# A change to a kernel

A Trainium2 kernel in raw Bass. Each change is traced through the code before it is run; then its result is given, and at the end why.

## The inputs

From the reference program:

~~~python
kernel_name = 'mk_gnn_resnorm_d4_gnn_r64_0a89d3'
~~~

The reference program's inputs, by name, type and shape:

~~~text
x: float32 [100000, 48]
src: int32 [25000]
dst: int32 [25000]
edge_attr_40: float32 [25000, 40]
edge_attr_48: float32 [25000, 48]
edge_weight: float32 [25000]
node_type_119: int32 [100000]
node_vec: float32 [100000]
L0_gnn_eps: float32 [1]
L1_gnn_W: float32 [48, 48]
L1_gnn_b: float32 [48]
L2_gnn_W: float32 [48, 48]
L2_gnn_b: float32 [48]
L3_gnn_W1: float32 [48, 40]
L3_gnn_b1: float32 [48]
L3_gnn_W2: float32 [48, 48]
L3_gnn_b2: float32 [48]
L3_gnn_emb: float32 [119, 32]
L3_gnn_adaptW: float32 [32, 32]
L3_gnn_gamma: float32 [48]
L3_gnn_beta: float32 [48]
~~~

## The kernel

This version passes the check below. Parts that the changes do not touch are left out, as marked.

~~~python
from contextlib import ExitStack, contextmanager
import concourse.bass as bass
from concourse import mybir
P = 128
D = 48
N = 100000
CN = 784
NP = P * CN
E = 25000
CE = 196
EP = P * CE
R = 28
H = 14
NBLK = CE // R
# ... lines 15 to 20 stand in the diff
EW = 91
Z = 120
G = 32
# ... lines 24 to 35 left out
    def __init__(self, sem, step=1):
        self.sem, self.step, self.n, self.turn = sem, step, 0, 0
    def add(self):
        self.n += self.step
        return self.step
    def up(self, times=1):
        self.n += self.step * times
        return self.now()
    def now(self):
        return self.turn + self.n
def sort_turns():
    now, turns = 0, []
# ... lines 48 to 53 left out
        now = (now + min(m, 8)) % 2
    return turns, now
@contextmanager
def loop(eng, times, per):
    with eng.Fori(0, times) as i:
        before = {c: c.n for c in per}
        for c, k in per.items():
            c.turn = i * (k * c.step)
        yield i
        for c, k in per.items():
            assert c.n - before[c] == k * c.step, (c.sem, c.n - before[c], k * c.step)
            c.turn = 0
    for c, k in per.items():
        c.n = before[c] + times * k * c.step
def bass_gnn(nc, A, OUT):
    ALU, ACT, X = mybir.AluOpType, mybir.ActivationFunctionType, mybir.AxisListType.X
    ctx = ExitStack()
    with ctx:
        def sb(name, shape, dt=F32):
            return ctx.enter_context(nc.sbuf_tensor(name, shape, dt))
        def ps(name):
            return ctx.enter_context(nc.psum_tensor(name, [P, 512], F32))
        def sem(name):
            return ctx.enter_context(nc.semaphore(name))
# ... lines 78 to 85 stand in the diff
        H2 = dram("h2_by_src", [EP, D])
        SRC_D = dram("src_by_dst", [EP + 2], I32)
        DST_D = dram("dst_by_dst", [EP + 2], I32)
        EW_D = dram("ew_by_dst", [EP])
# ... lines 90 to 92 left out
        def blk(table, k, w=D):
            return table.rearrange("(p c) d -> p c d", p=P)[:, bass.ds(k * R, R), 0:w]
        MG = sb("MG", [P, 1 + CE, D])
        M = MG[:, 1:1 + CE, :]
        XS = sb("XS", [P, CE, D])
        GX = sb("GX", [P, CE, RW - D])
        ring = sb("ring", [P, 2, H, RW])
        idx = sb("idx", [P, 2, H], I32)
        sumb = sb("sumb", [P, 2, D * (H + 1)])
        din = sb("din", [P, 2, R * XW])
        du = sb("du", [P, 2, R, D])
        sq = sb("sq", [P, 2, R, D])
# ... lines 105 to 111 stand in the diff
        c2s = sb("c2s", [P, 1])
        srs = sb("srs", [P, 2, R])
        deg = sb("deg", [P, CN])
        srcI = sb("srcI", [P, CE], I32)
# ... lines 116 to 129 left out
        t0 = sb("t0", [P, CE])
# ... lines 131 to 133 left out
        ident = sb("ident", [P, P])
# ... lines 135 to 138 left out
        w1b = sb("w1b", [97, 96])
# ... lines 140 to 145 left out
        c2e = sb("c2e", [P, 1])
# ... lines 147 to 150 left out
        eps2 = sb("eps2", [P, 1])
        rbc = sb("rbc", [P, D])
# ... lines 153 to 158 stand in the diff
        gflat = GX[:, :, :].rearrange("p c w -> p (c w)")
        iota = gflat[:, 0:CN // 2].bitcast(I16)
        ohc = gflat[:, 400:400 + 2 * CN].bitcast(BF16).rearrange("p (h c) -> p h c", h=4)
        ohp = gflat[:, 2000:2000 + 2 * P].bitcast(BF16).rearrange("p (h c) -> p h c", h=4)
        colf = gflat[:, 2300:2300 + CE]
        parf = gflat[:, 2500:2500 + CE]
# ... lines 165 to 171 stand in the diff
        zbs = du[:, :, :, :].rearrange("p h c d -> p (h c d)")[:, 1700:1700 + CE // 2].bitcast(BF16)
        zbd = du[:, :, :, :].rearrange("p h c d -> p (h c d)")[:, 1800:1800 + CE // 2].bitcast(BF16)
        pos = gflat[:, 7000:7000 + SORT_C].bitcast(I32)
        aez = gflat[0:G, 6800:6800 + Z]
# ... lines 176 to 195 left out
        psT = [ps("psT0"), ps("psT1")]
        psA, psB, psC, psG = ps("psA"), ps("psB"), ps("psC"), ps("psG")
        psO = [ps("psO0"), ps("psO1"), psA, psB, psC, psG]
        S = {n: sem(n) for n in (
# ... lines 200 to 205 left out
            "centered", "squared", "var_ready", "std_ready",
            "fill0", "fill1", "ring_free", "kept", "scanned", "xs_free", "sc0", "sc1", "stage_free",
            "rows_ready", "rows_new", "idx_ready", "s_done",
            "h_ready", "trans", "hT_ready", "mm", "mm_used", "ask_act", "act_done", "ask_pe", "pe_done",
# ... lines 210 to 216 stand in the diff
        def views(*names):
            return [Count(S[n], 16 if n in FROM_DMA else 1) for n in names]
        block = ctx.enter_context(nc.Block())
        @block.sync
        def _(sp):
            consts, edges, ea48, look = views("consts", "edges", "ea48", "look")
            for to, of in ((dstI[:, :], A["dst"][1:EP + 1]), (t0[:, :].bitcast(I32), A["dst"][2:EP + 2])):
                sp.dma_start(to, of.rearrange("(p c) -> p c", p=P)).then_inc(look.sem, look.add())
            for to, name in ((ident[:], "ident"), (iota, "iota"), (iotaz[:], "iotaz"), (identb[:], "identb"),
# ... lines 226 to 231 stand in the diff
            def sort_edges():
                g_ld, g_sorted, g_rows, g_ea, g_st = views("g_ld", "g_sorted", "g_rows", "g_ea", "g_st")
                sp.dma_start(vb[0:SORT_P, :].bitcast(I32), A["dst"][1:EP + 1].rearrange("(p c) -> p c", p=SORT_P)
# ... lines 235 to 239 left out
                sp.dma_start(srcI[:, :], SRT[1:EP + 1].rearrange("(p c) -> p c", p=P)).then_inc(g_ld.sem, g_ld.add())
# ... lines 241 to 255 left out
                for table, name in ((SRC_D, "src"), (DST_D, "dst")):
                    for at in (0, EP + 1):
                        sp.dma_start(table[at:at + 1], A[name][at:at + 1]).then_inc(g_st.sem, g_st.add())
# ... lines 259 to 276 left out
            ld, st = views("ld0", "ld1"), views("st0", "st1")
# ... lines 278 to 282 left out
            def xa_store(h, k):
                sp.wait_ge(col_ready.sem, col_ready.up())
                sp.dma_start(blk(XA, k, XW).rearrange("p c d -> p (c d)"), din[:, h, :]
                    ).then_inc(st[h].sem, st[h].add())
            xa_load(0, 0)
            xa_load(1, 1)
            with loop(sp, DBLK // 2 - 1, {xld[0]: 1, xld[1]: 1, st[0]: 1, st[1]: 1, col_ready: 2}) as i:
                for h in range(2):
                    xa_store(h, 2 * i + h)
                for h in range(2):
                    sp.wait_ge(st[h].sem, st[h].now())
# ... lines 294 to 296 left out
            for h in range(2):
                sp.wait_ge(st[h].sem, st[h].now())
# ... lines 299 to 306 left out
            in_free, out_ready = views("in_free", "out_ready")
            def load(h, k, table, w):
                sp.wait_ge(in_free.sem, in_free.up())
                sp.dma_start(din[:, h, 0:R * w], blk(table, k, w).rearrange("p c d -> p (c d)")
                    ).then_inc(ld[h].sem, ld[h].add())
# ... lines 312 to 318 stand in the diff
                for h in range(2):
                    load(h, h, table, w)
                with loop(sp, DBLK // 2 - 1, {ld[0]: 1, ld[1]: 1, in_free: 2, out_ready: 2,
                                              st[0]: len(tables), st[1]: len(tables)}) as i:
                    for h in range(2):
                        load(h, 2 * i + 2 + h, table, w)
                    for h in range(2):
                        store(h, 2 * i + h, tables)
                for h in range(2):
                    store(h, DBLK - 2 + h, tables)
# ... lines 329 to 336 stand in the diff
                with loop(sp, NBLK, {mld[0]: 2, mld[1]: 2, mld[2]: 2, mld[3]: 1, mfree: R // 4}) as i:
                    for g in range(R // 4):
                        sp.wait_ge(mfree.sem, mfree.up())
                        sp.dma_start(eaT[g], of[:, bass.ds(i * (R // 4) + g, 1), :].rearrange("a g w -> a (g w)")
# ... lines 341 to 355 left out
            with loop(sp, NBLK, {rec_ready: 1, rec_st: 1}) as i:
                cols = bass.ds(i * R, R)
                sp.wait_ge(rec_ready.sem, rec_ready.up())
                sp.dma_start(recv[:, cols, 0:D], M[:, cols, :]).then_inc(rec_st.sem, rec_st.add())
# ... lines 360 to 365 left out
        def _(pool):
            fill, sc = views("fill0", "fill1"), views("sc0", "sc1")
            ring_free, rows_ready = views("ring_free", "rows_ready")
            idx_ready, short_done, edges, rec_st = views("idx_ready", "short_done", "edges", "rec_st")
            last_row = pool.to_reg(NP - 1)
            last_edge = pool.to_reg(EP - 1)
            def gather_turn(table, w, of, c, **skip):
                h = c % 2
                pool.wait_ge(ring_free.sem, ring_free.up())
                for t in range(H):
                    pool.indirect_dma_start(
                        ring[:, h, t, 0:w], None, table,
                        bass.IndirectOffsetOnAxis(ap=of[:, c * H + t:c * H + t + 1], axis=0), **skip
                            ).then_inc(fill[h].sem, fill[h].add())
            def gather(table, w, of, first=0, **skip):
                for c in range(first, CE // H):
                    gather_turn(table, w, of, c, **skip)
                for h in range(2):
                    pool.wait_ge(fill[h].sem, fill[h].now())
            rb_st, (ring_read,) = views("rb_st0", "rb_st1"), views("ring_read")
            def ring_used(h):
                pool.wait_ge(ring_read.sem, ring_read.up())
                pool.wait_ge(rb_st[h].sem, rb_st[h].up())
            def gather_records(of):
                for c in range(CE // H):
                    if c >= 2:
                        ring_used(c % 2)
                    gather_turn(REC, RW, of, c)
            def gather_x2(of):
                for c in range(2):
# ... lines 396 to 409 stand in the diff
                            pool.sem_inc(S["stage_free"], 1)
                pool.wait_ge(sc[1].sem, sc[1].now())
                pool.sem_inc(S["stage_free"], 1)
                pool.sem_inc(S["s_done"], 1)
            def sort_edges():
                g_own, g_fill, g_free = views("g_pool", "g_fill", "g_free")
                pool.wait_ge(S["g_places"], 1)
                with loop(pool, CE // H, {g_own: 1, g_fill: H, g_free: 1}) as c:
                    nc.gpsimd.tensor_copy(idx[:, 0, :], srcI[:, bass.ds(c * H, H)]).then_inc(g_own.sem, g_own.add())
                    pool.wait_ge(g_own.sem, g_own.now())
                    pool.sem_inc(S["pool_turns"], 1)
                    for t in range(H):
                        pool.indirect_dma_start(
                            ring[:, 0, t, 0:EW], None, A["erec"],
                            bass.IndirectOffsetOnAxis(ap=idx[:, 0, t:t + 1], axis=0)).then_inc(g_fill.sem, g_fill.add())
# ... lines 425 to 432 left out
            gather(A["xaux"], XW, srcI)
            pool.wait_ge(S["xa_done"], 1)
# ... lines 435 to 442 stand in the diff
            pool.wait_ge(idx_ready.sem, idx_ready.up())
            gather_records(dstI)
            gather_x2(srcI)
            pool.wait_ge(S["h2_st"], 16 * NBLK)
# ... lines 447 to 451 left out
        def _(act):
            own, = views("act")
            fill = views("fill0", "fill1")
            spread, returned = views("spread", "returned")
            centered, var_ready, xs_free, rows_new, stage_free, scanned = views(
# ... lines 457 to 463 stand in the diff
                nc.scalar.activation(terms[:, h, :, 0:1],
                                     MG[:, bass.ds(c * H, 1), :].rearrange("p c d -> p d c"), ACT.Copy
                                     ).then_inc(spread.sem, spread.add())
# ... lines 467 to 482 stand in the diff
                                     sums[:, h, :, 1:H + 1].rearrange("p d c -> p c d"), ACT.Copy
                                     ).then_inc(returned.sem, returned.add())
                act.wait_ge(returned.sem, returned.now())
            def take(h, uses):
                act.wait_ge(fill[h].sem, fill[h].up(H))
                for to, of in uses:
                    nc.scalar.activation(to, of, ACT.Copy).then_inc(own.sem, own.add())
                act.wait_ge(own.sem, own.now())
                act.sem_inc(S["ring_free"], 1)
                act.sem_inc(S["kept"], 1)
            def squares(units):
                for h, u in units:
                    act.wait_ge(centered.sem, centered.up())
                    nc.scalar.activation(sq[:, h, :, :], u, ACT.Square).then_inc(S["squared"], 1)
            def roots(units, scale=1.0 / D):
                for h, u in units:
                    act.wait_ge(var_ready.sem, var_ready.up())
                    nc.scalar.activation(std[:, h, :], var[:, h, :], ACT.Sqrt, bias=lneps[:, 0:1],
                                         scale=scale).then_inc(S["std_ready"], 1)
# ... lines 502 to 512 stand in the diff
                for h in range(2):
                    act.wait_ge(stage_free.sem, stage_free.up())
                    nc.scalar.activation(stage[:, h, :, :], of[:, bass.ds((2 * i + h) * H, H), :], ACT.Copy
                                         ).then_inc(S["rows_ready"], 1)
            def function(of, what=ACT.Sqrt):
                act.wait_ge(ask.sem, ask.up())
                nc.scalar.activation(of, of, what).then_inc(S["act_done"], 1)
# ... lines 520 to 525 left out
            def degrees(k):
                for h in range(2):
                    act.wait_ge(xld[h].sem, xld[h].up())
                    rows_of, cols = din[:, h, :].rearrange("p (c w) -> p c w", w=XW), bass.ds((k + h) * R, R)
                    nc.scalar.activation(rows_of[:, :, D + 2], cum[:, cols], ACT.Copy).then_inc(own.sem, own.add())
                    nc.scalar.activation(rows_of[:, :, D + 3], deg[:, cols], ACT.Copy).then_inc(own.sem, own.add())
# ... lines 532 to 546 left out
            with loop(act, NBLK, {own: 10, fill[0]: H, fill[1]: H, xs_free: 2, centered: PER, var_ready: PER}) as i:
                for h in range(2):
# ... lines 549 to 551 left out
                    take(h, [(XS[:, cols, :], ring[:, h, :, 0:D]),
                             (nv[:, cols], ring[:, h, :, D]),
                             (zd[:, cols], ring[:, h, :, D + 1].bitcast(I32)),
                             (place[:, cols], ring[:, h, :, D + 2]),
                             (dg[:, cols], ring[:, h, :, D + 3])])
# ... lines 557 to 575 stand in the diff
            mt, = views("mlp_t")
            mfree = S["mlp_free"]
            def one_hots():
# ... lines 579 to 585 stand in the diff
                    nc.scalar.activation(h1T[0:D, :], psA[0:D, :], ACT.Silu, bias=bm1[:, 0:1]).then_inc(S["mlp_a"], 1)
                    if not (last and g == R // 4 - 1):
# ... lines 588 to 597 stand in the diff
            function(t1[:, :])
            def update():
                evacuate()
# ... lines 601 to 605 left out
            update()
            to_stage(XS, 4)
# ... lines 608 to 613 stand in the diff
            def dense_pair():
                squares(pair)
                for h in range(2):
                    act.wait_ge(var_ready.sem, var_ready.up())
# ... lines 618 to 622 left out
                    act.sem_inc(S["std_ready"], 1)
                norm(pair)
            def records(c, h):
                cols = bass.ds(c * H, H)
                act.wait_ge(fill[h].sem, fill[h].up(H))
                act.dma_start(by_src[:, cols, :], ring[:, h, :, :]).then_inc(rb_st[h].sem, rb_st[h].add())
                nc.scalar.activation(nv[:, cols], ring[:, h, :, 2 * D], ACT.Copy).then_inc(own.sem, own.add())
                nc.scalar.activation(put4[:, cols], ring[:, h, :, PLACE], ACT.Copy).then_inc(own.sem, own.add())
                act.wait_ge(own.sem, own.now())
                act.sem_inc(S["ring_free"], 1)
# ... lines 633 to 635 left out
            act.wait_ge(S["by_src"], 1)
# ... lines 637 to 652 left out
                act.sem_inc(S["ring_free"], 1)
# ... lines 654 to 661 left out
            for i in range(NBLK):
                evacuate()
                cols = bass.ds(i * R, R)
                act.wait_ge(h2_ready.sem, h2_ready.up())
                act.dma_start(h2_rows[:, cols, :], M[:, cols, :]).then_inc(h2_st.sem, h2_st.add())
# ... lines 667 to 677 left out
            act.wait_ge(h2_st.sem, h2_st.now())
            def terms_of(c, h, last=False):
                act.wait_ge(ring_read.sem, ring_read.up())
                refill(h)
                act.sem_inc(S["ring_free"], 1)
                unit = [(h, du[:, h, 0:H, :])]
                act.wait_ge(centered.sem, centered.up())
                nc.scalar.activation(sq[:, h, 0:H, :], du[:, h, 0:H, :], ACT.Square).then_inc(S["squared"], 1)
                before(c, h)
                act.wait_ge(var_ready.sem, var_ready.up())
                nc.scalar.activation(std[:, h, 0:H], var[:, h, 0:H], ACT.Sqrt, bias=lneps[:, 0:1],
                                     scale=1.0 / D).then_inc(S["std_ready"], 1)
# ... lines 690 to 696 stand in the diff
                for h in range(2):
                    terms_of(2 * i + h, h)
# ... lines 699 to 704 left out
            with loop(act, NBLK, {stage_free: 2, rows_new: 1, centered: 2, var_ready: 2}) as i:
                norm([(0, su[:, :, :])])
                norm([(0, su[:, :, :])])
                to_stage(XS, i)
        @block.tensor
        def _(pe):
# ... lines 711 to 717 stand in the diff
                T.transpose(psG[0:D + 1, 0:P], tail[:, :], ident[:, :]).then_inc(S["pe_done"], 1)
# ... lines 719 to 733 stand in the diff
                for k in range(4 * len(blocks)):
                    g = k % 4
                    pe.wait_ge(hT_ready.sem, hT_ready.up())
                    used = mm_used.up()
                    if k < 2:
                        pe.wait_ge(mm_used.sem, used)
# ... lines 740 to 746 stand in the diff
                        turn(k + 2)
            def sort_edges():
                g_ask, g_rows, g_copied = views("g_ask", "g_rows", "g_copied")
                for n in sort_turns()[0]:
                    pe.wait_ge(g_ask.sem, g_ask.up())
                    for h in range(2):
                        last = T.transpose(psT[0][:, h * P:(h + 1) * P], (vb, va)[n][:, h * P:(h + 1) * P], ident[:, :])
                    last.then_inc(S["g_turned"], 1)
# ... lines 755 to 767 left out
            T.matmul(psG[0:G, 0:Z], adT, embT, start=True, stop=True).then_inc(S["pe_done"], 1)
            pe.wait_ge(ask.sem, ask.up())
            T.matmul(psG[0:Z, 0:Z], embT, aez, start=True, stop=True).then_inc(S["pe_done"], 1)
# ... lines 771 to 773 left out
            def count_edges(g, start, stop):
                pe.wait_ge(hot.sem, hot.up())
                for c in range(2):
                    last = T.matmul((psA, psB)[c][:, 0:CN // 2], ohp[:, g, :],
                                    ohc[:, g, c * (CN // 2):(c + 1) * (CN // 2)],
                                    start=start, stop=stop, skip_group_check=True)
                last.then_inc(S["counted"], 1)
# ... lines 781 to 789 left out
            for n in sort_turns()[0]:
                pe.wait_ge(ask.sem, ask.up())
                for h in range(2):
                    last = T.transpose(psT[0][:, h * P:(h + 1) * P], (vb, va)[n][:, h * P:(h + 1) * P], ident[:, :])
                last.then_inc(S["pe_done"], 1)
            flip()
            flip_back(0)
            for h in range(2):
# ... lines 798 to 804 stand in the diff
                pe.wait_ge(hots.sem, hots.up())
                pe.sem_inc(S["pe_turns"], 1)
                for j in range(4):
                    last = T.transpose(psO[0][0:Z, 0:256].bitcast(BF16)[:, j * P:(j + 1) * P],
                                       ohs[:, OH[g], j, :], identb[:, :])
                last.then_inc(S["mlp_t"], 1)
            def factors(last_block=False):
                for g in range(R // 4):
# ... lines 813 to 816 left out
                    for j in range(4):
                        for part in range(3):
                            last = T.matmul(bank[:, j * Z:(j + 1) * Z], zT[:, j * P:(j + 1) * P], logit[:, part, :],
                                            start=part == 0, stop=part == 2)
                    last.then_inc(S["mlp_o"], 1)
                    pe.wait_ge(mld[g % 4].sem, mld[g % 4].up())
                    pe.sem_inc(S["pe_turns"], 1)
                    T.matmul(psA[0:D, :], wm1[:, :], eaT[g], start=True, stop=True).then_inc(S["mlp_t"], 1)
# ... lines 825 to 827 left out
                    for j in range(4):
                        last = T.matmul((psG, psT[1], psG, psT[1], psG, psT[1], psT[0])[g][:, j * D:(j + 1) * D],
                                        h1T[:, j * P:(j + 1) * P], wm2[:, :], start=True, stop=True)
                    last.then_inc(S["mlp_g"], 1)
# ... lines 832 to 853 left out
        def _(dve):
            V = nc.vector
            own, = views("dve")
            def one(instruction):
                instruction.then_inc(own.sem, own.add())
                dve.wait_ge(own.sem, own.now())
            def along(t, w=D):
                return t.unsqueeze(2).broadcast_to([P, t.shape[1], w])
# ... lines 862 to 864 left out
            ld, st, xld = views("ld0", "ld1"), views("st0", "st1"), views("xa_ld0", "xa_ld1")
            squared, std_ready, kept, mm, counted = views("squared", "std_ready", "kept", "mm", "counted")
            mm_used, spread, returned = views("mm_used", "spread", "returned")
            fill = views("fill0", "fill1")
# ... lines 869 to 871 left out
            def ask_pe():
                dve.sem_inc(S["ask_pe"], 1)
# ... lines 874 to 884 stand in the diff
            one(V.scalar_tensor_tensor(rbc[:, :], mu[:, 0, 0:1].broadcast_to([P, D]), -1.0 / D, rows[:, 0, :],
                                       ALU.mult, ALU.add))
            dve.sem_inc(S["init"], 1)
            dve.sem_inc(mm_used.sem, mm_used.up(2))
            dve.sem_inc(S["in_free"], 2)
# ... lines 890 to 901 left out
                def one(instruction):
                    instruction.then_inc(own.sem, own.add())
                    dve.wait_ge(own.sem, own.now())
# ... lines 905 to 1042 left out
            def summed(h, parts=3):
                dve.wait_ge(spread.sem, spread.up(parts))
                scan(h).then_inc(S["scanned"], 1)
# ... lines 1046 to 1083 left out
            def norm(units, factor=None, free=False, stores=False, keep=None):
                for h, x, u, out in units:
                    V.tensor_reduce(mu[:, h, :], x, X, ALU.add).then_inc(own.sem, own.add())
                dve.wait_ge(own.sem, own.now())
                for h, x, u, out in units:
                    V.scalar_tensor_tensor(u, along(mu[:, h, :]), -1.0 / D, x, ALU.mult, ALU.add
                                           ).then_inc(S["centered"], 1)
                for h, x, u, out in units:
                    dve.wait_ge(squared.sem, squared.up())
                    if free:
                        dve.sem_inc(S["in_free"], 1)
                    V.tensor_reduce(var[:, h, :], sq[:, h, :, :], X, ALU.add).then_inc(S["var_ready"], 1)
                for h, x, u, out in units:
                    dve.wait_ge(std_ready.sem, std_ready.up())
                    V.reciprocal(srs[:, h, :], std[:, h, :]).then_inc(own.sem, own.add())
                    if keep:
                        V.tensor_copy(keep(h), var[:, h, :]).then_inc(own.sem, own.add())
                dve.wait_ge(own.sem, own.now())
                for h, x, u, out in units:
                    if stores:
                        dve.wait_ge(st[h].sem, st[h].now())
                    if factor is None:
                        V.tensor_tensor(out, u, along(srs[:, h, :]), ALU.mult).then_inc(own.sem, own.add())
                    else:
                        V.scalar_tensor_tensor(out, u, factor, along(srs[:, h, :]), ALU.mult, ALU.mult
                                               ).then_inc(own.sem, own.add())
                dve.wait_ge(own.sem, own.now())
            NORM1, NORM2 = 3, 6
            DU = [du[:, h, :, :] for h in range(2)]
            DO = [do[:, h, :, :] for h in range(2)]
            pair = [(h, DU[h], DU[h], DO[h]) for h in range(2)]
            def wide(h, w):
                return din[:, h, 0:R * w].rearrange("p (c w) -> p c w", w=w)[:, :, 0:D]
            one(V.memset(t0[:, :], 1.0))
# ... lines 1118 to 1144 stand in the diff
                    n = 4 if g == 3 else 8
                    dve.wait_ge(mm.sem, mm.up())
                    V.scalar_tensor_tensor(DU[h][:, 8 * g:8 * g + n, :],
                                           psO[(4 * h + g) % 6][:, 0:n * D].rearrange("p (c d) -> p c d", d=D), 0.0,
                                           x(g, n), ALU.max, ALU.add).then_inc(mm_used.sem, mm_used.add())
            with loop(dve, NBLK, {own: 2 * NORM2, mm: 16, mm_used: 16, ld[0]: 2, ld[1]: 2, st[0]: 2, st[1]: 2,
                                  squared: PER, std_ready: PER}) as i:
# ... lines 1152 to 1158 stand in the diff
                    for h in range(2):
                        st[h].n += 16
                    dve.sem_inc(S["out_ready"], 2)
            for h in range(2):
                dve.wait_ge(st[h].sem, st[h].now())
# ... lines 1164 to 1169 stand in the diff
            ask_act()
            one(V.scalar_tensor_tensor(t1[:, :], t1[:, :], 1.0, t0[:, :], ALU.add, ALU.mult))
# ... lines 1172 to 1174 left out
            mo, mg = views("mlp_o", "mlp_g")
# ... lines 1176 to 1181 left out
            def factors(i, last=False):
                for g in range(R // 4):
# ... lines 1184 to 1190 stand in the diff
                        "p (c z) -> p c z", z=Z), ohd[:, OH[g], :, :], ALU.mult))
                    one(V.tensor_reduce(lg[:, :], prod, X, ALU.add))
                    dve.wait_ge(mg.sem, mg.up())
                    one(V.tensor_tensor(gsum, (psG, psT[1], psG, psT[1], psG, psT[1], psT[0])[g][:, 0:4 * D].rearrange(
# ... lines 1195 to 1202 stand in the diff
            carries(False)
            one(V.tensor_scalar(t0[:, :], cnt[:, :], 1.0, None, ALU.max))
# ... lines 1205 to 1212 left out
            with loop(dve, NBLK, {own: 2 + 1 + NORM1, mm: 4, mm_used: 4, squared: 1, std_ready: 1}) as i:
# ... lines 1214 to 1220 left out
                dve.sem_inc(S["rows_new"], 1)
# ... lines 1222 to 1259 left out
            dve.sem_inc(S["by_src"], 1)
            def dense_pair():
                for h in range(2):
                    dve.wait_ge(ld[h].sem, ld[h].up())
                    V.tensor_tensor(DU[h], wide(h, D), down(rbc[:, :]), ALU.add).then_inc(S["centered"], 1)
                for h in range(2):
                    dve.wait_ge(squared.sem, squared.up())
                    dve.sem_inc(S["in_free"], 1)
                    V.tensor_reduce(var[:, h, :], sq[:, h, :, :], X, ALU.add).then_inc(S["var_ready"], 1)
                for h in range(2):
                    dve.wait_ge(std_ready.sem, std_ready.up())
# ... lines 1271 to 1273 left out
                for h in range(2):
                    V.tensor_tensor(DU[h], DU[h], along(srs[:, h, :]), ALU.mult).then_inc(own.sem, own.add())
                    one(V.tensor_tensor(sr2[:, h, :], sr2[:, h, :], std[:, h, :], ALU.mult))
                for h in range(2):
                    dve.wait_ge(st[h].sem, st[h].now())
# ... lines 1279 to 1281 left out
                for h in range(2):
                    V.scalar_tensor_tensor(DU[h], DO[h], 1.0, DU[h], ALU.add, ALU.mult).then_inc(own.sem, own.add())
                dve.wait_ge(own.sem, own.now())
                for h in range(2):
                    V.tensor_tensor(DU[h], DU[h], down(rows[:, 2, :]), ALU.add).then_inc(own.sem, own.add())
# ... lines 1287 to 1290 left out
                dve.sem_inc(S["out_ready"], 2)
            def records(h):
                dve.wait_ge(fill[h].sem, fill[h].up(H))
                V.tensor_tensor(terms[:, h, :, 1:H + 1].rearrange("p d c -> p c d"), ring[:, h, :, 0:D],
# ... lines 1295 to 1301 stand in the diff
            PAIR = 4 + 4 + 2 + 2 + 2 + NORM2
            record_turn = {fill[0]: H, fill[1]: H, spread: 4, ring_read: 2}
            with loop(dve, REC_PAIRS, {own: PAIR, **record_turn, **pair_turn}) as i:
# ... lines 1305 to 1310 left out
            dve.wait_ge(returned.sem, returned.up(2 * NBLK))
# ... lines 1312 to 1315 left out
            with loop(dve, NBLK, {own: 3, mm: 4, mm_used: 4}) as i:
# ... lines 1317 to 1327 left out
                dve.sem_inc(S["h2_ready"], 1)
# ... lines 1329 to 1340 left out
                V.tensor_tensor(u, ring[:, h, :, 0:D], back[:, h, :, 0:D], ALU.add).then_inc(S["ring_read"], 1)
# ... lines 1342 to 1346 left out
                V.tensor_reduce(var[:, h, 0:H], q, X, ALU.add).then_inc(S["var_ready"], 1)
# ... lines 1348 to 1379 left out
                dve.sem_inc(S["rows_new"], 1)
def kernel(**inputs):
# ... lines 1382 to 1400 left out
    xaux = np.zeros((NP, XW), f32)
# ... lines 1402 to 1414 left out
        now = (place >> (m - 8)) & 1 if m < 15 else 0
# ... lines 1416 to 1442 left out
~~~

## The check

Each version is built for the chip and then run in the instruction-level simulator with its race detector on. The run must end, and the outputs must be finite and agree with the reference within bounds. A version can fail by a data race, a semaphore race, a deadlock, NaN or inf, wrong values, a read of memory that it has not written, or a refusal by the build. The simulator fills memory that was never written with NaN and refuses most reads of bytes that still belong to an earlier tile.

## Change 1, to the kernel above

~~~diff
--- before.py
+++ after.py
@@ -15,6 +15,7 @@
 DBLK = CN // R
 PER = DBLK // NBLK
 XW = 52
+YW = D + 1
 RW = 99
 DIS, PLACE = D + 49, D + 50
 A_DIM = 40
@@ -78,8 +79,8 @@
         def dram(name, shape, dt=F32):
             return nc.dram_tensor(name, shape, dt, kind="Internal").ap()
         XA = dram("xa_table", [NP, XW])
-        X1 = dram("x1_table", [NP, D])
-        Y1 = dram("y1_table", [NP, D])
+        X1 = dram("x1_table", [NP, YW])
+        Y1 = dram("x1_with_degree", [NP, YW])
         X2 = dram("x2_table", [NP, D])
         REC = dram("edge_records", [EP, RW])
         RECB = dram("records_by_src", [EP, RW])
@@ -105,7 +106,8 @@
         do = sb("do", [P, 2, R, D])
         sub = sb("sub", [P, 2, D * (H + 1)])
         mask = sb("mask", [P, D, H + 1], BF16)
-        hT = sb("hT", [97, 2, 512])
+        hT = sb("hT", [98, 2, 512])
+        w1c = sb("w1c", [98, 96])
         mu = sb("mu", [P, 2, R])
         var = sb("var", [P, 2, R])
         std = sb("std", [P, 2, R])
@@ -153,6 +155,7 @@
         zero1 = sb("zero1", [P, 1])
         flag = sb("flag", [1, 2], I32)
         stage = sumb[:, :, 0:H * D].rearrange("p h (c d) -> p h c d", d=D)
+        stage1 = sumb[:, :, 0:H * YW].rearrange("p h (c d) -> p h c d", d=YW)
         sums = sumb[:, :, :].rearrange("p h (d c) -> p h d c", d=D)
         su = sub[:, :, :].rearrange("p h w -> p (h w)")[:, 0:R * D].rearrange("p (c d) -> p c d", d=D)
         terms = sub[:, :, :].rearrange("p h (d c) -> p h d c", d=D)
@@ -165,7 +168,7 @@
         tmpf = gflat[:, 2700:2700 + CE]
         embT = gflat[0:G, 6000:6000 + Z]
         adT = gflat[0:G, 6200:6200 + G]
-        dy = gflat[:, 3000:3000 + 2 * R * D].rearrange("p (h c d) -> p h c d", h=2, d=D)
+        do1 = gflat[:, 3000:3000 + 2 * R * YW].rearrange("p (h c d) -> p h c d", h=2, d=YW)
         OH = (0, 1, 0, 1, 0, 1, 2)
         ohs, ohd = (t[:, :, :, :].rearrange("p h c d -> p (h c d)")[:, 0:3 * 2 * Z].bitcast(BF16).rearrange(
             "p (k c z) -> p k c z", k=3, z=Z) for t in (du, sq))
@@ -210,7 +213,7 @@
             "mlp_ld0", "mlp_ld1", "mlp_ld2", "mlp_ld3", "mlp_free", "hots", "mlp_t", "mlp_a", "mlp_o", "mlp_g",
             "mlp_used",
             "rec_ready", "rec_st", "srt_ready", "srt_st", "srt_ld",
-            "rb_st0", "rb_st1", "rb_ld0", "rb_ld1", "ring_read", "h2_ready", "h2_st", "by_src")}
+            "rb_st0", "rb_st1", "rb_ld0", "rb_ld1", "ring_read", "h2_ready", "h2_st", "by_src", "w1c")}
         FROM_DMA = ("look", "g_ld", "g_fill", "g_st", "consts", "edges", "ea48", "xa_ld0", "xa_ld1", "ld0", "ld1",
                     "st0", "st1", "fill0", "fill1", "sc0", "sc1", "mlp_ld0", "mlp_ld1", "mlp_ld2", "mlp_ld3", "rec_st",
                     "srt_st", "srt_ld", "rb_st0", "rb_st1", "rb_ld0", "rb_ld1", "h2_st")
@@ -226,6 +229,10 @@
                              (w1b[:], "w1b"), (w2b[:], "w2b"), (wm1[:], "wm1"), (bm1[:], "bm1"), (wm2[:], "wm2"),
                              (embT, "embT"), (adT, "adT"), (psgn[:], "psgn"), (pos, "pos")):
                 sp.dma_start(to, A[name]).then_inc(consts.sem, consts.add())
+            sp.wait_ge(S["w1c"], 1)
+            for at, of in ((0, 0), (D + 1, D)):
+                sp.dma_start(w1c[at:at + D, :], A["w1b"][of:of + D, :]).then_inc(consts.sem, consts.add())
+            sp.dma_start(w1c[2 * D + 1:2 * D + 2, :], A["w1b"][2 * D:2 * D + 1, :]).then_inc(consts.sem, consts.add())
             for j, name in enumerate(("b2", "gamma", "beta")):
                 sp.dma_start(rows[:, j, :], A[name].broadcast_to([P, D])).then_inc(consts.sem, consts.add())
             sp.dma_start(c2e[:, :], A["eps"].broadcast_to([P, 1])).then_inc(consts.sem, consts.add())
@@ -312,7 +319,7 @@
             def store(h, k, tables):
                 sp.wait_ge(out_ready.sem, out_ready.up())
                 for buf, table in tables:
-                    sp.dma_start(blk(table, k), buf[:, h, :, :]).then_inc(st[h].sem, st[h].add())
+                    sp.dma_start(blk(table, k, buf.shape[3]), buf[:, h, :, :]).then_inc(st[h].sem, st[h].add())
             def dense(table, w, tables, before=None):
                 if before:
                     before()
@@ -329,8 +336,8 @@
                 for h in range(2):
                     sp.wait_ge(st[h].sem, st[h].now())
                 sp.sem_inc(S["short_done"], 1)
-            dense(A["xaux"], XW, [(do, X1), (dy, Y1)])
-            dense(X1, D, [(do, X2)])
+            dense(A["xaux"], XW, [(do1, X1), (do1, Y1)])
+            dense(X1, YW, [(do, X2)])
             mld, (mfree,) = views("mlp_ld0", "mlp_ld1", "mlp_ld2", "mlp_ld3"), views("mlp_free")
             def edge_features(of):
                 before = [m.n for m in mld + [mfree]]
@@ -396,14 +403,14 @@
                     ring_used(c)
                     gather_turn(X2, D, of, c)
                 gather(X2, D, of, first=2)
-            def scatter(table):
+            def scatter(table, rows_of=stage):
                 for c in range(CE // H):
                     h = c % 2
                     pool.wait_ge(rows_ready.sem, rows_ready.up())
                     for t in range(H):
                         pool.indirect_dma_start(
                             table, bass.IndirectOffsetOnAxis(ap=put[:, c * H + t:c * H + t + 1], axis=0),
-                            stage[:, h, t, :], None, bounds_check=last_row, oob_is_err=False
+                            rows_of[:, h, t, :], None, bounds_check=last_row, oob_is_err=False
                                 ).then_inc(sc[h].sem, sc[h].add())
                         if t == H // 2 and c:
                             pool.wait_ge(sc[1 - h].sem, sc[1 - h].now())
@@ -435,8 +442,9 @@
             gather(XA, XW, dstI)
             pool.wait_ge(idx_ready.sem, idx_ready.up())
             pool.wait_ge(short_done.sem, short_done.up())
-            scatter(Y1)
-            gather(Y1, D, srcI)
+            scatter(Y1, stage1)
+            gather(Y1, YW, srcI)
+            ring_read.n = CE // H
             pool.wait_ge(short_done.sem, short_done.up())
             scatter(X2)
             pool.wait_ge(rec_st.sem, rec_st.up(1 + NBLK))
@@ -457,7 +465,7 @@
                 "centered", "var_ready", "xs_free", "rows_new", "stage_free", "scanned")
             trans, ask = views("trans", "ask_act")
             act.wait_ge(S["init"], 1)
-            act.wait_ge(S["consts"], 16 * 17)
+            act.wait_ge(S["consts"], 16 * 20)
             act.sem_inc(S["ring_free"], 2)
             act.sem_inc(S["stage_free"], 2)
             def before(c, h):
@@ -467,16 +475,6 @@
                 nc.scalar.activation(mask[:, :, 1:H + 1],
                                      cont[:, bass.ds(c * H, H)].unsqueeze(1).broadcast_to([P, D, H]),
                                      ACT.Copy).then_inc(spread.sem, spread.add())
-            def take_terms(c, h, uses=()):
-                act.wait_ge(fill[h].sem, fill[h].up(H))
-                for to, of in uses:
-                    nc.scalar.activation(to, of, ACT.Copy).then_inc(own.sem, own.add())
-                nc.scalar.activation(terms[:, h, :, 1:H + 1], ring[:, h, :, 0:D].rearrange("p c d -> p d c"), ACT.Copy
-                                     ).then_inc(spread.sem, spread.add())
-                act.wait_ge(own.sem, own.now())
-                act.wait_ge(spread.sem, spread.now())
-                act.sem_inc(S["ring_free"], 1)
-                before(c, h)
             def give_back(c, h):
                 act.wait_ge(scanned.sem, scanned.up())
                 nc.scalar.activation(M[:, bass.ds(c * H, H), :],
@@ -502,11 +500,11 @@
             def norm(units, scale=1.0 / D):
                 squares(units)
                 roots(units, scale)
-            def evacuate(groups=range(4)):
+            def evacuate(groups=range(4), tall=96):
                 for g in groups:
                     w = 256 if g == 3 else 512
                     act.wait_ge(trans.sem, trans.up())
-                    nc.scalar.activation(hT[0:96, g % 2, 0:w], psT[g % 2][0:96, 0:w], ACT.Copy
+                    nc.scalar.activation(hT[0:tall, g % 2, 0:w], psT[g % 2][0:tall, 0:w], ACT.Copy
                                          ).then_inc(S["hT_ready"], 1)
             def to_stage(of, i):
                 act.wait_ge(rows_new.sem, rows_new.up())
@@ -557,19 +555,28 @@
             function(t0[:, :])
             with loop(act, NBLK, {centered: 1, var_ready: 1}) as i:
                 norm([(0, su[:, :, :])])
+            def to_stage1(i):
+                act.wait_ge(rows_new.sem, rows_new.up())
+                for h in range(2):
+                    cols = bass.ds((2 * i + h) * H, H)
+                    act.wait_ge(stage_free.sem, stage_free.up())
+                    nc.scalar.activation(stage1[:, h, :, 0:D], XS[:, cols, :], ACT.Copy).then_inc(own.sem, own.add())
+                    nc.scalar.activation(stage1[:, h, :, D], t0[:, cols], ACT.Copy).then_inc(own.sem, own.add())
+                    act.wait_ge(own.sem, own.now())
+                    act.sem_inc(S["rows_ready"], 1)
             def short1(i, last=False):
-                to_stage(M, i)
+                to_stage1(i)
                 for q in range(PER // 2):
                     ahead = not (last and q == PER // 2 - 1)
-                    evacuate()
+                    evacuate(tall=97)
                     if ahead:
-                        evacuate((0, 1))
+                        evacuate((0, 1), 97)
                     squares(pair)
                     if ahead:
-                        evacuate((2, 3))
+                        evacuate((2, 3), 97)
                     roots(pair)
-            evacuate()
-            with loop(act, NBLK - 1, {stage_free: 2, rows_new: 1, centered: PER, var_ready: PER, trans: 4 * PER}) as i:
+            evacuate(tall=97)
+            with loop(act, NBLK - 1, {own: 4, stage_free: 2, rows_new: 1, centered: PER, var_ready: PER, trans: 4 * PER}) as i:
                 short1(i)
             short1(NBLK - 1, True)
             function(t1[:, :], ACT.Sin)
@@ -579,7 +586,7 @@
                 act.wait_ge(mt.sem, mt.up())
                 nc.scalar.activation(zT, psO[0][0:Z, 0:256].bitcast(BF16), ACT.Copy).then_inc(S["mlp_a"], 1)
             def factors(i, last=False):
-                take_terms(2 * i, 0)
+                before(2 * i, 0)
                 for g in range(R // 4):
                     act.wait_ge(mt.sem, mt.up())
                     act.sem_inc(mfree, 1)
@@ -588,10 +595,10 @@
                         one_hots()
                     if g == 2:
                         give_back(2 * i, 0)
-                        take_terms(2 * i + 1, 1)
+                        before(2 * i + 1, 1)
                 give_back(2 * i + 1, 1)
             one_hots()
-            with loop(act, NBLK - 1, {mt: 2 * R // 4, fill[0]: H, fill[1]: H, spread: 6, scanned: 2, returned: 2}) as i:
+            with loop(act, NBLK - 1, {mt: 2 * R // 4, spread: 4, scanned: 2, returned: 2}) as i:
                 factors(i)
             factors(NBLK - 1, True)
             function(t0[:, :])
@@ -608,6 +615,7 @@
             update()
             to_stage(XS, 5)
             to_stage(XS, 6)
+            fill[0].n = fill[1].n = 3 * CE // 2 * 16
             rb_ld, h2_ready = views("rb_ld0", "rb_ld1"), views("h2_ready")[0]
             rb_st, (ring_read, h2_st) = views("rb_st0", "rb_st1"), views("ring_read", "h2_st")
             by_src = RECB.rearrange("(p c) w -> p c w", p=P)
@@ -690,7 +698,7 @@
                 give_back(c, h)
                 if not last:
                     load_back(c + 2, h)
-            ring_read.n = CE // H
+            ring_read.n = 2 * CE // H
             term_turn = {own: 2, scanned: 2, spread: 4, returned: 2, centered: 2, var_ready: 2, ring_read: 2,
                          rb_ld[0]: 1, rb_ld[1]: 1}
             with loop(act, LAST_PAIRS, {**term_turn, own: 6, centered: 6, var_ready: 6}) as i:
@@ -711,7 +719,7 @@
             T = nc.tensor
             hot, ask, h_ready, hT_ready, mm_used = views("hot", "ask_pe", "h_ready", "hT_ready", "mm_used")
             ld = views("ld0", "ld1")
-            pe.wait_ge(S["consts"], 16 * 17)
+            pe.wait_ge(S["consts"], 16 * 20)
             pe.wait_ge(S["init"], 1)
             def flip():
                 pe.wait_ge(ask.sem, ask.up())
@@ -719,15 +727,16 @@
             def flip_back(at):
                 pe.wait_ge(ask.sem, ask.up())
                 T.transpose(psG[:, P:P + D + 1], shT[:, at:at + P], ident[0:D + 1, 0:D + 1]).then_inc(S["pe_done"], 1)
-            def product(blocks, weights):
+            def product(blocks, weights, w=D):
+                tall = D + w
                 def turn(k):
                     rows_of, h = blocks[k // 4]
                     g = k % 4
                     if g == 0 and h is not None:
                         pe.wait_ge(ld[h].sem, ld[h].up())
                     for j in range(2 if g == 3 else 4):
-                        last = T.transpose(psT[g % 2][0:96, j * P:(j + 1) * P],
-                                           rows_of[:, (4 * g + j) * 96:(4 * g + j + 1) * 96], ident[:, :])
+                        at = 2 * (4 * g + j) * w
+                        last = T.transpose(psT[g % 2][0:tall, j * P:(j + 1) * P], rows_of[:, at:at + tall], ident[:, :])
                     last.then_inc(S["trans"], 1)
                 turn(0)
                 turn(1)
@@ -740,7 +749,7 @@
                     elif k >= 6:
                         pe.wait_ge(mm_used.sem, used - 4)
                     for j in range(2 if g == 3 else 4):
-                        last = T.matmul(psO[k % 6][:, j * 96:(j + 1) * 96], hT[0:97, g % 2, j * P:(j + 1) * P],
+                        last = T.matmul(psO[k % 6][:, j * 96:(j + 1) * 96], hT[0:tall + 1, g % 2, j * P:(j + 1) * P],
                                         weights[:, :], start=True, stop=True)
                     last.then_inc(S["mm"], 1)
                     if k + 2 < 4 * len(blocks):
@@ -798,7 +807,7 @@
                 ld[h].n = 16 * DBLK // 2
             with loop(pe, NBLK, {ld[0]: PER // 2, ld[1]: PER // 2, hT_ready: 4 * PER, mm_used: 4 * PER}) as i:
                 for _ in range(PER // 2):
-                    product([(din[:, h, :], h) for h in range(2)], w1b)
+                    product([(din[:, h, :], h) for h in range(2)], w1c, YW)
             hots, ma, mused = views("hots", "mlp_a", "mlp_used")
             mld = views("mlp_ld0", "mlp_ld1", "mlp_ld2", "mlp_ld3")
             def one_hots(g):
@@ -874,11 +883,12 @@
                 dve.wait_ge(pe_done.sem, pe_done.up())
             V.memset(hT[:, :, :], 1.0).then_inc(own.sem, own.add())
             V.memset(lneps[:, :], EPS).then_inc(own.sem, own.add())
+            V.memset(w1c[32:64, :], 0.0).then_inc(S["w1c"], 1)
             V.memset(eps2[:, :], EPS * EPS).then_inc(own.sem, own.add())
             V.memset(zero1[:, :], 0.0).then_inc(own.sem, own.add())
             V.memset(mask[:, :, 0:1], 0.0).then_inc(own.sem, own.add())
             V.memset(MG[:, 0:1, :], 0.0).then_inc(own.sem, own.add())
-            dve.wait_ge(S["consts"], 16 * 17)
+            dve.wait_ge(S["consts"], 16 * 20)
             one(V.tensor_scalar(c2e[:, :], c2e[:, :], 2.0, None, ALU.add))
             one(V.tensor_scalar(rows[:, 0, :], rows[:, 0, :], 0.0, None, ALU.max))
             one(V.tensor_reduce(mu[:, 0, 0:1], rows[:, 0, :], X, ALU.add))
@@ -1118,27 +1128,29 @@
             counts(t0[:, :])
             carries(True)
             one(V.scalar_tensor_tensor(c2s[:, :], c2e[:, :], 1.0 / D, c2e[:, :], ALU.mult, ALU.mult))
-            with loop(dve, NBLK, {own: 2 * NORM2, ld[0]: 2, ld[1]: 2, st[0]: 4, st[1]: 4,
+            with loop(dve, NBLK, {own: 2 * (NORM2 + 2), ld[0]: 2, ld[1]: 2, st[0]: 4, st[1]: 4,
                                   squared: PER, std_ready: PER}) as i:
                 for q in range(PER // 2):
                     for h in range(2):
                         dve.wait_ge(ld[h].sem, ld[h].up())
-                    norm([(h, wide(h, XW), DU[h], DO[h]) for h in range(2)], factor=c2e[:, 0:1], free=True, stores=True)
+                    norm([(h, wide(h, XW), DU[h], do1[:, h, :, 0:D]) for h in range(2)], factor=c2e[:, 0:1], free=True,
+                         stores=True)
                     for h in range(2):
-                        V.tensor_tensor(dy[:, h, :, :], DO[h],
-                                        along(deg[:, bass.ds((PER * i + 2 * q + h) * R, R)]), ALU.mult
-                                        ).then_inc(S["out_ready"], 1)
+                        V.tensor_copy(do1[:, h, :, D], deg[:, bass.ds((PER * i + 2 * q + h) * R, R)]
+                                      ).then_inc(own.sem, own.add())
+                    dve.wait_ge(own.sem, own.now())
+                    for h in range(2):
                         st[h].n += 32
+                    dve.sem_inc(S["out_ready"], 2)
             dve.wait_ge(kept.sem, kept.up(2 * NBLK))
             one(V.tensor_scalar(t0[:, :], dg[:, :], 1.0, None, ALU.max))
             ask_act()
             one(V.reciprocal(t0[:, :], t0[:, :]))
-            with loop(dve, NBLK, {own: 4 + NORM1, squared: 1, std_ready: 1}) as i:
+            with loop(dve, NBLK, {own: 3 + NORM1, squared: 1, std_ready: 1}) as i:
                 cols = bass.ds(i * R, R)
                 carried(cols)
                 one(V.scalar_tensor_tensor(su[:, :, :], XS[:, cols, :], c2e[:, 0:1], M[:, cols, :], ALU.mult, ALU.add))
                 norm([(0, su[:, :, :], su[:, :, :], XS[:, cols, :])])
-                one(V.tensor_tensor(M[:, cols, :], XS[:, cols, :], along(t0[:, cols]), ALU.mult))
                 dve.sem_inc(S["rows_new"], 1)
             def taken(h, x):
                 for g in range(4):
@@ -1152,7 +1164,7 @@
                 for q in range(PER // 2):
                     for h in range(2):
                         dve.wait_ge(ld[h].sem, ld[h].up())
-                        taken(h, lambda g, n: wide(h, D)[:, 8 * g:8 * g + n, :])
+                        taken(h, lambda g, n: wide(h, YW)[:, 8 * g:8 * g + n, :])
                         dve.wait_ge(mm_used.sem, mm_used.now())
                         dve.sem_inc(S["in_free"], 1)
                     norm(pair, stores=True)
@@ -1164,6 +1176,7 @@
             V.tensor_copy(zbs, zs[:, :]).then_inc(own.sem, own.add())
             V.tensor_copy(zbd, zd[:, :]).then_inc(own.sem, own.add())
             V.memset(h1T, 1.0).then_inc(own.sem, own.add())
+            V.memset(hT[96:98, :, :], 1.0).then_inc(own.sem, own.add())
             one(V.tensor_scalar(t0[:, :], ew[:, :], 6.0, 0.5, ALU.is_lt, ALU.mult))
             one(V.tensor_scalar(t1[:, :], ew[:, :], 0.0, 6.0, ALU.max, ALU.min))
             one(V.tensor_scalar(t1[:, :], t1[:, :], -3.14159265358979 / 6, 3.14159265358979 / 2, ALU.mult, ALU.add))
@@ -1184,7 +1197,7 @@
                     if not (last and g == R // 4 - 1):
                         one_hots(i * R + 4 * (g + 1), (g + 1) % (R // 4))
                     if g in (0, 4):
-                        summed(g // 4)
+                        messages(g // 4)
                     c4 = bass.ds(i * R + 4 * g, 4)
                     dve.wait_ge(mo.sem, mo.up())
                     one(V.tensor_tensor(prod, (psB, psC, psB, psC, psB, psC, psO[1])[g][:, 0:4 * Z].rearrange(
@@ -1195,8 +1208,19 @@
                         "p (c d) -> p c d", d=D), along(lg[:, :]), ALU.add))
                     dve.sem_inc(S["mlp_used"], 1)
                     one(V.tensor_tensor(GX[:, c4, 0:D], gsum, along(t1[:, c4]), ALU.mult))
+            ring_read, = views("ring_read")
+            def messages(h):
+                dve.wait_ge(fill[h].sem, fill[h].up(H))
+                V.tensor_tensor(terms[:, h, :, 1:H + 1].rearrange("p d c -> p c d"), ring[:, h, :, 0:D],
+                                along(ring[:, h, :, D]), ALU.mult).then_inc(ring_read.sem, ring_read.add())
+                dve.wait_ge(ring_read.sem, ring_read.now())
+                dve.sem_inc(S["ring_free"], 1)
+                summed(h, 2)
+            for h in range(2):
+                fill[h].n = 2 * CE // 2 * 16
             one_hots(0, 0)
-            with loop(dve, NBLK - 1, {own: 6 * R // 4, mo: R // 4, mg: R // 4, spread: 6}) as i:
+            with loop(dve, NBLK - 1, {own: 6 * R // 4, mo: R // 4, mg: R // 4, spread: 4, ring_read: 2,
+                                      fill[0]: H, fill[1]: H}) as i:
                 factors(i)
             factors(NBLK - 1, True)
             dve.wait_ge(returned.sem, returned.up(2 * NBLK))
@@ -1295,7 +1319,6 @@
                                 along(ring[:, h, :, DIS]), ALU.mult).then_inc(S["ring_read"], 1)
                 dve.wait_ge(S["ring_read"], ring_read.up())
                 summed(h, 2)
-            ring_read, = views("ring_read")
             for h in range(2):
                 fill[h].n = 3 * CE // 2 * 16
             pair_turn = {ld[0]: 1, ld[1]: 1, st[0]: 1, st[1]: 1, squared: 4, std_ready: 4}
~~~

### Trace

1. The hunks in order.
 - Sizes: YW=49. X1 and Y1 become [NP,49]. hT grows to 98 partitions, and w1c [98,96] is new.
 - Views: stage1 lies over sumb; do1 replaces dy in gflat. Semaphore "w1c" is new.
 - SP: three w1c loads on consts; store width follows buf.shape[3]; dense tables become do1 and YW.
 - Pool: scatter takes rows_of; the Y1 gather takes 49 columns; ring_read.n=14.
 - ACT: consts 16*20; take_terms goes; evacuate(tall); to_stage1; factors uses before; fill.n and ring_read.n are reset.
 - PE: product(w) with w1c.
 - DVE: w1c memset, new first dense loop, short loop without the M product, wide(h, YW), hT[96:98] memset, messages(h), loop counts.

2. w1c: who writes each row? `V.memset(w1c[32:64, :], 0.0)` starts at partition 32. SP waits for it, then loads rows 0..47 and 49..96 (at=0 and at=49), and row 97 from w1b row 96. Row 48 keeps the memset's zero. All 98 rows are written. Overlapping rows 32..47 and 49..63 are ordered by the semaphore wait. The memset precedes DVE's consts wait, so SP's wait is met. Three extra DMAs make 17 into 20, and each printed consts wait changed.

3. product with w=49: at = 98*(4g+j), tall=97. First: columns 0..96, so row 48 of hT is node A's degree, rows 49..96 node B. Last (g=3, j=1): at=1274, end 1371, within 28*49=1372. The matmul uses hT[0:98]: degree times zero row 48, and row 97 is 1.0 from the opening memset. ACT writes only hT[0:97] there. K=98 and N=96 fit the array and a bank. Could the degree be inf, making 0*inf NaN? A source with no in-edge was already gathered as x1*deg from Y1, so a finite result there needed a finite factor. The conversion of deg is not printed.

4. Does row 96 return to 1.0 for later products over hT[0:97]? `V.memset(hT[96:98, :, :], 1.0)` follows the loop in which taken waits for every mm, so all PE reads, and the ACT writes before them, are finished. The next `one(...)` waits on own, and ask_act follows, so ACT's later evacuations, which write only 0:96, and PE's reads come after. Ordered both ways.

5. do1: 3000+2744=5744, below embT at 6000 and above tmpf's end at 2896; other gflat views on left-out lines cannot be checked. Writes: norm waits `st[h].now()` before the output into columns 0:48; tensor_copy writes column 48; own is waited, then out_ready goes up by 2. Per q, own is 6+2, so per trip 16 = 2*(NORM2+2). st gains 32 per half per q, so 64 = 4*16. Both stores read completed data. The next load is `blk(X1, k, 49)`, full rows, 1372 words in a din half of 1456.

6. stage1: 14*49=686 of 720 words per half. to_stage1 waits stage_free, copies XS and t0, waits own, then signals; own is 4 per trip. New reader: ACT now reads t0, which DVE overwrites in `V.tensor_scalar(t0, ew...)`. Is that ordered? The last short1 runs to_stage1(6), waits own, then does squares; DVE needs those `squared` counts in its dense loop before leaving it. That closes the hazard. XS is next written in the update loop, far later. Dropping the M product removes one own (4 to 3) and leaves M to be overwritten by give_back.

7. messages takes the ring from ACT. Fill: each gather gives 98*16=1568 per half. DVE starts at 2*196//2*16=3136 and waits 3360 for turn 0 and 4704 for the seventh turn, matching its later reset to 3*196//2*16=4704. ACT, having skipped this gather, is reset to 4704 as well.

8. ring_free: two initial credits plus 28 ACT releases. Y1 turn 0 waits 29, turn 1 waits 30, turn 2 waits 31, which only DVE's first release can meet. After turn 13 the total is 44; records turns 0 and 1 wait 43 and 44. ACT's next releases need record fills, which come after those. ACT also waits by_src before its record turns, and DVE raises by_src after its last message, so the two incrementers are never concurrent. Half reuse is right: 43 requires Y1 turn 12, the same half.

9. ring_read: messages adds 14. Pool sets n=14, so records c=2 waits 15; its 12 calls plus two in gather_x2 end at 28. DVE continues from 14 in records. ACT starts terms_of from 28, so its next wait is 29. ACT's left-out lines 637 to 652 cannot be checked, but the assignment fixes the count afterwards.

10. spread: before() gives two increments, the removed copy was the third. `summed(h, 2)` twice gives 4 per trip; both loop dictionaries say 4. messages waits ring_read before scan, so the multiplied terms are complete. Column 0 and mask come from ACT before spread.

11. Reuse of terms and mask: before(2i+1,1) follows give_back(2i,0), which waited scanned, so the shared mask is free. terms half 0 is rewritten by DVE after its own scan, whose completion ACT saw and returned. sums over stage1: pool waits sc of both halves before the Y1 gather, and scan follows the fill wait, so no scatter is still reading.

12. Deadlock? ACT issues before(0,0), then waits mt. DVE at g=0 waits fill and spread, neither depending on a later ACT step; give_back at g=2 needs the scan from g=0, and the final one that from g=4. Pool's third turn needs only messages. No cycle. The last trip has the same order.

13. Operand rules: the partition starts are 0, 32 and 96. messages uses SBUF inputs from the same partitions. Scatter rows and table rows are both 49 wide; buf.shape[3] is 48 for do and 49 for do1. w1c adds 384 bytes per partition; the whole total cannot be formed from the printed lines.

14. No fault stands. The riskiest new access is DVE's read and release of the ring, closed by the fill reset to 3136 and by the ring_read offsets of 14 and 28; next is row 96 of hT, closed by the mm waits and the memset. Remaining doubt lies in left-out views and the space total. The forecast is that the change passes.

Verdict before the run: it passes the check (chance of passing: 83 in 100).

### Result

The version passed the check. It also gave the right result on a Trainium2 chip.

## Why change 1 passed

A near version failed with a data race:

~~~text
RaceCondition: Single-core race (core 0)
WRITE(x1_table) without proper synchronization with prior op READ(x1_table) that updates ld1 to 240, but this WRITE only waited on ld1 >= 224. Both are SDMA packets (numbered per (queue, engine) ring, over the whole run, in the order their producers registered them): prior is packets on HWDGE queue of SP (qSPDynamicHW) engines 0,1,2,3,4,5,6,7,8,9,10,11,12,13,14,15 (#144 on engine 0); current is packet #392 on SWDGE queue 0 (qPoolDynamic) engine 1: different DMA queues, and nothing but a waited semaphore orders packets across queues. Remedy: wait the earlier DMA's semaphore before issuing the l [cut]
[cut]
~~~

From that version to this one:

~~~diff
--- before.py
+++ after.py
@@ -81,4 +81,5 @@
         XA = dram("xa_table", [NP, XW])
         X1 = dram("x1_table", [NP, YW])
+        Y1 = dram("x1_with_degree", [NP, YW])
         X2 = dram("x2_table", [NP, D])
         REC = dram("edge_records", [EP, RW])
@@ -336,5 +337,5 @@
                     sp.wait_ge(st[h].sem, st[h].now())
                 sp.sem_inc(S["short_done"], 1)
-            dense(A["xaux"], XW, [(do1, X1)])
+            dense(A["xaux"], XW, [(do1, X1), (do1, Y1)])
             dense(X1, YW, [(do, X2)])
             mld, (mfree,) = views("mlp_ld0", "mlp_ld1", "mlp_ld2", "mlp_ld3"), views("mlp_free")
@@ -442,6 +443,6 @@
             pool.wait_ge(idx_ready.sem, idx_ready.up())
             pool.wait_ge(short_done.sem, short_done.up())
-            scatter(X1, stage1)
-            gather(X1, YW, srcI)
+            scatter(Y1, stage1)
+            gather(Y1, YW, srcI)
             ring_read.n = CE // H
             pool.wait_ge(short_done.sem, short_done.up())
@@ -1128,5 +1129,5 @@
             carries(True)
             one(V.scalar_tensor_tensor(c2s[:, :], c2e[:, :], 1.0 / D, c2e[:, :], ALU.mult, ALU.mult))
-            with loop(dve, NBLK, {own: 2 * (NORM2 + 2), ld[0]: 2, ld[1]: 2, st[0]: 2, st[1]: 2,
+            with loop(dve, NBLK, {own: 2 * (NORM2 + 2), ld[0]: 2, ld[1]: 2, st[0]: 4, st[1]: 4,
                                   squared: PER, std_ready: PER}) as i:
                 for q in range(PER // 2):
@@ -1140,5 +1141,5 @@
                     dve.wait_ge(own.sem, own.now())
                     for h in range(2):
-                        st[h].n += 16
+                        st[h].n += 32
                     dve.sem_inc(S["out_ready"], 2)
             dve.wait_ge(kept.sem, kept.up(2 * NBLK))
~~~

The place most easily broken is the DRAM table that the scatter rewrites. After the first dense pass SP does `sp.wait_ge(st[h].sem, st[h].now())` and `sp.sem_inc(S["short_done"], 1)`, then starts `dense(X1, YW, [(do, X2)])` at once. Pool, freed by that `short_done`, scatters while those loads run. This version stores do1 twice, `[(do1, X1), (do1, Y1)]`, and Pool uses `scatter(Y1, stage1)` and `gather(Y1, YW, srcI)`, so no load of that pass reads scattered rows. Y1's stores end before `short_done`, and scatter waits its own `sc` counts before the gather.

The near version had only X1, with `scatter(X1, stage1)`. DBLK = 784/28 = 28, so each half makes 14 loads in the first pass: 14*16 = 224. The message's READ raises ld1 to 240, the first half-1 load of `dense(X1, ...)`; the WRITE on Pool's SWDGE queue, which is the scatter, the only printed Pool write to X1, was ordered only after 224. The message and the Trainium skill's DMA page give the same rule: only a waited semaphore orders such DMAs. The kernel before the change also kept two tables. The near version's effect on a chip is not run.

The trace in hindsight. The deciding place was not examined: no step asks whether the scatter can meet the loads of `dense(X1, ...)`; step 5 checks do1's placement, its stores and the load width, not that order, and step 14 ranks the ring's release first. The pass was therefore reached without closing the main risk. Steps 7 to 9 recount correctly (3136, 3360, 4704; 29 to 44; 14 and 28) and close the ring. Steps 5, 9 and 13 left open unseen gflat views, ACT lines and the space total, and step 3 left the degree's conversion; the pass shows no harmful overlap, no overflow and no NaN on the tested inputs.

To carry over. When a table is both stored by one queue and later scattered into by another, list every read of that table still in flight at the scatter and find the semaphore wait between them; here separate X1 and Y1 tables remove the need for one.
